# A change to a kernel

A Trainium2 kernel in Tile for eight cores. Each change is traced through the code before it is run; then its result is given, and at the end why.

## The inputs

From the reference program:

~~~python
kernel_name = 'mk_adaln_d1_jaxref_r8_cde214'
_drawn_inputs = setup_float32
def setup_float32(seed: int=0):
    np.random.seed(seed)
    _w = jnp.asarray
    def _L0_attn_setup():
        import math
        import jax, jax.numpy as jnp
        import numpy as np
        N_HEADS = 16
        D_EMBED = 128
        key = jax.random.key(0)
        ks = jax.random.split(key, 5)
        b, l, d = (2, 256, D_EMBED)
        return {'x': jax.random.normal(ks[0], (b, l, d), dtype=jnp.float32), 'w_in': jax.random.normal(ks[1], (3 * d, d), dtype=jnp.float32) * 0.02, 'b_in': jax.random.normal(ks[2], (3 * d,), dtype=jnp.float32) * 0.02, 'w_out': jax.random.normal(ks[3], (d, d), dtype=jnp.float32) * 0.02, 'b_out': jax.random.normal(ks[4], (d,), dtype=jnp.float32) * 0.02}
    _L0_attn_in = _L0_attn_setup()
    def _L0_ffn_setup():
        import jax, jax.numpy as jnp
        import numpy as np
        B, S, D, E, F = (2, 256, 128, 14, 256)
        key = jax.random.key(0)
        k = jax.random.split(key, 4)
        h = jax.random.normal(k[0], (B, S, D), dtype=jnp.float32)
        router_w = jax.random.normal(k[1], (D, E), dtype=jnp.float32) * 0.02
        w1 = jax.random.uniform(k[2], (E, D, F), dtype=jnp.float32, minval=-1.0, maxval=1.0) * float(np.sqrt(6.0 / D))
        w2 = jax.random.uniform(k[3], (E, F, D), dtype=jnp.float32, minval=-1.0, maxval=1.0) * float(np.sqrt(6.0 / F))
        b1 = jnp.zeros((E, F), dtype=jnp.float32)
        b2 = jnp.zeros((E, D), dtype=jnp.float32)
        return {'h': h, 'router_w': router_w, 'w1': w1, 'b1': b1, 'w2': w2, 'b2': b2}
    _L0_ffn_in = _L0_ffn_setup()
    _L0_c = _w((lambda *s: np.random.randn(*s).astype(np.float32) * 0.05)(32, 128))
    _L0_wmod = _w((lambda *s: np.random.randn(*s).astype(np.float32) * 0.05)(128, 6 * 128) * 128 ** (-0.5))
    _d = {'L0_attn_x': _L0_attn_in['x'], 'L0_attn_w_in': _L0_attn_in['w_in'], 'L0_attn_b_in': _L0_attn_in['b_in'], 'L0_attn_w_out': _L0_attn_in['w_out'], 'L0_attn_b_out': _L0_attn_in['b_out'], 'L0_ffn_router_w': _L0_ffn_in['router_w'], 'L0_ffn_w1': _L0_ffn_in['w1'], 'L0_ffn_b1': _L0_ffn_in['b1'], 'L0_ffn_w2': _L0_ffn_in['w2'], 'L0_ffn_b2': _L0_ffn_in['b2'], 'L0_c': _L0_c, 'L0_wmod': _L0_wmod}
    _x0 = _d['L0_attn_x']
    _d['L0_attn_x'] = jax.random.normal(jax.random.fold_in(jax.random.key(0), 1), (32, 256, 128), dtype=_x0.dtype)
    del _x0
    return _d
def setup_float32(seed=0):
    import zlib
    import numpy as np
    out = dict(_drawn_inputs(seed))
    spreads = {'L0_ffn_b1': (0.0, 2.0), 'L0_ffn_b2': (0.0, 2.0)}
    factors = {'L0_attn_w_in': 4.175, 'L0_attn_b_in': 8.0, 'L0_attn_w_out': 4.152, 'L0_attn_b_out': 8.0}
    for name, (base, spread) in spreads.items():
        noise = np.random.default_rng([zlib.crc32(name.encode()), seed]).standard_normal(out[name].shape)
        drawn = base * np.exp(spread * noise) if base else spread * noise
        out[name] = jnp.asarray(drawn.astype(out[name].dtype))
    for name, factor in factors.items():
        out[name] = (out[name] * factor).astype(out[name].dtype)
    return out
def setup_inputs():
    return {k: jnp.asarray(v).astype(jnp.bfloat16) for k, v in setup_float32(0).items()}
~~~

## The kernel

This version passes the check below. Lines that stand in the diff are not repeated here, as marked.

~~~python
# ... lines 1 to 4 stand in the diff
I32 = mybir.dt.int32
ALU = mybir.AluOpType
ACT = mybir.ActivationFunctionType
AX = mybir.AxisListType
ET = mybir.EngineType
NB = 4
E = 14
CAP = 48
S = E * CAP
KP = 112
KT = S // KP
W2 = 2 * CAP
CH = [(0, 5), (5, 10), (10, 14)]
# ... lines 18 to 40 stand in the diff
    return {"L0_attn_x": (cores, None, None), "L0_c": (cores, None)}
def kernel(tc, ins, outs):
    nc = tc.nc
    V, A, P, T = nc.vector, nc.scalar, nc.gpsimd, nc.tensor
    out = outs[0]
    x_d, c_d, wmod_d = ins["L0_attn_x"], ins["L0_c"], ins["L0_wmod"]
    w_in_d, b_in_d = ins["L0_attn_w_in"], ins["L0_attn_b_in"]
    w_out_d, b_out_d = ins["L0_attn_w_out"], ins["L0_attn_b_out"]
    rw_d, w1_d, b1_d = ins["L0_ffn_router_w"], ins["L0_ffn_w1"], ins["L0_ffn_b1"]
    w2_d, b2_d = ins["L0_ffn_w2"], ins["L0_ffn_b2"]
    with (
        tc.sbuf_pool(name="const", bufs=1) as cp,
        tc.psum_pool(name="banks", bufs=1) as pp,
    ):
        phys = [pp.tile([128, 512], F32, name=f"bank{i}") for i in range(8)]
        made = [0]
        def bank(dt=F32):
            p = phys[BANKS[made[0]] if made[0] < len(BANKS) else made[0] % 7]
            made[0] += 1
            return p[:] if dt == F32 else p[:].bitcast(dt)
        def sb(shape, dt, name):
            return cp.tile(shape, dt, name=name)
# ... lines 63 to 70 stand in the diff
        wout = sb([128, 128], BF16, "wout")
        win = sb([128, 3, 128], BF16, "win")
        binc = sb([128, 3], BF16, "binc")
        bout = sb([128, 1], BF16, "bout")
        rw = sb([128, E], BF16, "rw")
        w1 = sb([128, E, 128, 2], BF16, "w1")
        w2 = sb([128, E, 2, 128], BF16, "w2")
        b1 = sb([128, 256], BF16, "b1")
        b2 = sb([E, 128], BF16, "b2")
        def load_x(h):
            nc.sync.dma_start(
                out=x_sb[:, 2 * h : 2 * h + 2, :].rearrange("p b (j d) -> p b j d", j=2),
                in_=x_d[2 * h : 2 * h + 2].rearrange("b (p j) d -> p b j d", j=2),
            )
        nc.sync.dma_start(out=ct[:], in_=c_d[:, :].rearrange("b d -> d b"))
        load_x(0)
        nc.sync.dma_start(out=wmod[:], in_=wmod_d[:, :])
        nc.sync.dma_start(out=wout[:], in_=w_out_d[:, :])
        nc.sync.dma_start(out=win[:], in_=w_in_d[:, :].rearrange("(k p) d -> p k d", p=128))
        load_x(1)
        nc.sync.dma_start(out=binc[:], in_=b_in_d[:].rearrange("(k p) -> p k", p=128))
        nc.sync.dma_start(out=bout[:], in_=b_out_d[:].rearrange("(p o) -> p o", o=1))
        nc.sync.dma_start(out=rw[:], in_=rw_d[:, :])
        V.memset(b1[:], 0.0)
        nc.sync.dma_start(out=b1[0:E], in_=b1_d[:, :])
        nc.sync.dma_start(out=b2[:], in_=b2_d[:, :])
        for lo, hi in CH:
            nc.sync.dma_start(
                out=w1[:, lo:hi].rearrange("d e f i -> d e (f i)"), in_=w1_d[lo:hi].rearrange("e d f -> d e f"))
            nc.sync.dma_start(
                out=w2[:, lo:hi].rearrange("f e i d -> f e (i d)"),
                in_=w2_d[lo:hi].rearrange("e (f i) d -> f e (i d)", i=2))
# ... lines 103 to 109 stand in the diff
        cen = sb([128, 128], F32, "cen")
        pick = sb([128, 3, 16, 8], BF16, "pick")
        rwf = sb([128, E], F32, "rwf")
        desc = sb([128, E], F32, "desc")
        base = sb([1, E], BF16, "base")
        upper = sb([128, 128], BF16, "upper")
        iota_s = sb([128, S], FP16, "iota_s")
        iota_p = sb([128, KT], F32, "iota_p")
        op(V=lambda: V.memset(ones[:], 1.0))
        op(V=lambda: V.memset(onesf[:], 1.0))
        op(V=lambda: V.memset(eps[:], 1e-5))
        op(A=lambda: A.activation(warm[:, 0:1], onesf[:, 0:1], ACT.Tanh))
        def diagonal(t, src):
            return P.affine_select(t[:], src[:], [[1, 128]], ALU.is_equal, 0.0, base=0, channel_multiplier=-1)
        op(P=lambda: diagonal(ident, ones))
        for k in range(3):
            op(P=lambda k=k: P.affine_select(
                pick[:, k], ones[:].rearrange("p (h i) -> p h i", h=16),
                [[24, 16], [1, 8]], ALU.is_equal, 0.0, base=16 - 128 * k, channel_multiplier=-1))
        op(P=lambda: diagonal(identf, onesf))
        op(P=lambda: P.tensor_scalar(cen[:], identf[:], -1.0 / 128, None, ALU.add))
        op(P=lambda: P.tensor_copy(rwf[:], rw[:]))
        def iota(t, step, n, first, chan):
            return P.iota(t[:], [[step, n]], base=first, channel_multiplier=chan, allow_small_or_imprecise_dtypes=True)
        op(P=lambda: iota(desc, -1, E, E, 0))
        op(P=lambda: iota(base, CAP, E, 0, 0))
        op(P=lambda: P.affine_select(upper[:], ones[:], [[1, 128]], ALU.is_gt, 0.0, base=0, channel_multiplier=-1))
        op(P=lambda: iota(iota_s, 1, S, 0, 0))
        op(P=lambda: iota(iota_p, KP, KT, 0, 1))
        op(P=lambda: P.tensor_copy(identh[:], identf[:]))
        SA, CA1, SB, CB1 = range(4)
        th = sb([128, NB], F32, "th")
        hilo = sb([128, 2, NB], BF16, "hilo")
        sc = sb([128, NB], F32, "sc")
        op(A=lambda: A.activation(th[:], ct[:], ACT.Tanh, scale=0.5))
        op(A=lambda: A.activation(warm[:, 1:2], onesf[:, 0:1], ACT.Sqrt))
        op(V=lambda: V.scalar_tensor_tensor(hilo[:, 0, :], th[:], 1.0, ct[:], ALU.add, ALU.mult))
        op(V=lambda: V.scalar_tensor_tensor(sc[:], th[:], 1.0, ct[:], ALU.add, ALU.mult))
        op(V=lambda: V.tensor_tensor(hilo[:, 1, :], sc[:], hilo[:, 0, :], ALU.subtract))
        pm = [bank(), bank()]
        def mod_matmul(n, blk):
            o = pm[n > 1][:, n * NB : (n + 1) * NB]
            lhs = wmod[:, blk * 128 : (blk + 1) * 128]
            return [T.matmul(o, lhs, hilo[:, i, :], start=(i == 0), stop=(i == 1)) for i in range(2)]
        op(T=lambda: mod_matmul(0, 2) + mod_matmul(1, 5))
        op(T=lambda: mod_matmul(2, 0) + mod_matmul(3, 1) + mod_matmul(4, 3) + mod_matmul(5, 4))
        g2 = pm[0][:, 0 : 2 * NB]
        sgn = sb([128, 2 * NB], F32, "sgn")
        mag = sb([128, 2 * NB], F32, "mag")
        hg = sb([128, 2 * NB], F32, "hg")
        gb = sb([128, NB], F32, "gb")
        mod = sb([128, 4, NB], F32, "mod")
        op(V=lambda: V.tensor_scalar(sgn[:], g2, 0.0, 0.5, ALU.is_ge, ALU.subtract))
        op(V=lambda: V.tensor_tensor(mag[:], g2, sgn[:], ALU.mult))
        op(V=lambda: V.scalar_tensor_tensor(hg[:], mag[:], 0.25, sgn[:], ALU.max, ALU.mult))
        op(V=lambda: V.tensor_scalar(mod[:].rearrange("p k b -> p (k b)"), pm[1][:, 2 * NB : 6 * NB], 0.5, None,
                                     ALU.mult))
        op(V=lambda: V.tensor_scalar(mod[:, 1:4:2], mod[:, 1:4:2], 1.0, None, ALU.add))
        op(V=lambda: V.tensor_scalar(gb[:], hg[:, NB : 2 * NB], 2.0, None, ALU.mult))
        wot = sb([128, 128], BF16, "wot")
        wv = sb([128, 129], BF16, "wv")
# ... lines 171 to 185 stand in the diff
                               start=(k == 0), stop=False) for k in range(3)])
        op(T=lambda: [T.matmul(pv[:, 128:129], pick[:, k].rearrange("p h i -> p (h i)"), binc[:, k : k + 1],
                               start=False, stop=(k == 2)) for k in range(3)])
        copy(wv[:], pv[:, 0:129])
        op(T=lambda: [T.matmul(pgg[:, 0:129], wot[:], wv[:], start=True, stop=True)])
# ... lines 191 to 199 stand in the diff
                pe[:, 0:256], gmat[:], diag[:, 2 * h : 2 * h + 2].rearrange("p b d -> p (b d)"),
# ... lines 201 to 216 stand in the diff
        op(V=lambda: V.tensor_tensor(b2g[:], pb2[:, 0:E].unsqueeze(1).broadcast_to([128, NB, E]),
                                     gb[:].unsqueeze(2).broadcast_to([128, NB, E]), ALU.mult))
        x1 = sb([128, NB * 2, 128], F32, "x1")
        xn2b = sb([128, NB * 2, 128], BF16, "xn2b")
        slots = sb([128, NB * 2], F32, "slots")
# ... lines 222 to 228 stand in the diff
            for t in range(4):
                op(V=lambda t=t: V.bn_stats(st[:, t], src(t)))
            for t in range(4):
                op(V=lambda t=t: V.bn_aggr(mv[:, t], st[:, t]))
            op(A=lambda: A.activation(r[:], mv[:, :, 1], ACT.Sqrt, bias=eps[:]))
            op(V=lambda: V.reciprocal(r[:], r[:]))
            op(V=lambda: V.scalar_tensor_tensor(nm[:], mv[:, :, 0], -1.0, r[:], ALU.mult, ALU.mult))
            return r, nm
        def attention(h):
# ... lines 238 to 280 stand in the diff
            mask = sb([128, 4, E], BF16, f"mask{h}")
            mx, slh = sb([128, 4], F32, f"mx{h}"), sb([128, 4], FP16, f"slh{h}")
            cols = slice(4 * h, 4 * h + 4)
# ... lines 284 to 290 stand in the diff
            op(V=lambda: V.scalar_tensor_tensor(eq[:], d[:], 0.0, dsc, ALU.is_ge, ALU.mult))
            op(V=lambda: V.tensor_reduce(m2[:, cols], eq[:], AX.X, ALU.max))
            op(V=lambda: V.tensor_tensor(mask[:], dsc, m2[:, cols].unsqueeze(2).broadcast_to([128, 4, E]),
                                         ALU.is_equal))
            pr = bank()[:, 0 : 4 * E].rearrange("p (t e) -> p t e", e=E)
            op(T=lambda: [T.matmul(pr, ones[0:1, :], base[:].unsqueeze(1).broadcast_to([1, 4, E]),
                                   start=True, stop=False)])
            op(T=lambda: [T.matmul(pr, upper[:], mask[:], start=False, stop=False),
                          T.matmul(pr[:, 1:4:2], ones[:], mask[:, 0:4:2], start=False, stop=True)])
            op(T=lambda: [T.matmul(pcnt[:, (2 * h) * E : (2 * h + 2) * E].rearrange("p (g e) -> p g e", g=2),
# ... lines 301 to 414 stand in the diff
                    V.tensor_scalar(lowm[:], q[:], float(S), MISS, ALU.is_lt, ALU.mult)
# ... lines 416 to 428 stand in the diff
                for step in steps:
                    if step == "W":
                        T.matmul(phys[7][:, 0:256], ones[:], onesf[:].bitcast(BF16), start=True, stop=True)
                    else:
                        ops[int(step[:-1])][step[-1]]()
        plan = PLAN.split()
        cut = plan.index("X")
        issue(plan[:cut])
        overflow()
        issue(plan[cut + 1 :])
        with tc.collective(replica_groups=[list(range(8))], shared_outs=[t[:] for t in every], sems=NB) as cc:
            for b in range(NB):
                inc = cc.remote_dma_broadcast_einops(
                    every[b][:], x2[b][:], remote_sem=cc.sems[b], repeat="R p f -> S p R f")
                cc.wait_inc(cc.sems[b], inc, acquire=[every[b][:]])
        ov = out.rearrange("(r b) (p j) d -> b p r (j d)", b=NB, j=2)
        for b in range(NB):
            nc.sync.dma_start(out=ov[b], in_=every[b][:])
~~~

## The check

Each version is built for the chip and then run in the instruction-level simulator with its race detector on. The run must end, and the outputs must be finite and agree with the reference within bounds. A version can fail by a data race, a semaphore race, a deadlock, NaN or inf, wrong values, a read of memory that it has not written, or a refusal by the build. The simulator fills memory that was never written with NaN and refuses most reads of bytes that still belong to an earlier tile. Tile gives a tile its slot at its first write; tiles of one tag take their slots in the order in which the code first writes them, while other ready work may be reordered; a deadlock over slots is found when the kernel is built.

## Change 1, to the kernel above

~~~diff
--- before.py
+++ after.py
@@ -1,4 +1,4 @@
-from concourse import mybir
+from concourse import bass, mybir
 F32 = mybir.dt.float32
 BF16 = mybir.dt.bfloat16
 FP16 = mybir.dt.float16
@@ -18,23 +18,24 @@
 MISS = 8192.0
 ROUNDS = -(-256 // CAP)
 PLAN = """
-0V 2V 1V W W W 7P W 18A 5P W W 8P W 6P W W 4P 9P 59V 57T 3A 17A 60V 14P 20V 19V 56T 62V 21V 61V 22T 13P 66V 63V
-23T 65V 16P 64V 24V 32T 12P 67A 25V 11P 27V 15P 86V 80T 68V 28V 90V 69V 33T 84V 81T 10P 71A 70V 131T 30T W 88V
-83V W 72A W 26V W 48V W 40V 34A 42V 73A 74T 43V W 87V 31A 49V 41V 77T 75A 85V 35T W W 78V W 36A 89V 37V 44T 29V
-91A 38V 46T 39V 45A 58T 92V 47A 82T 93V 76T 96V 95A 94V 79T 104A 97V 50T 109V 106A 98T 110V 101T 113V 111V 51A
-52T 99A 108V 105T 115V 114V 112V 102A 107T 116A 53A 123A 117V 100T 118V 124V 103T 119A 125V 147V 54T 170T 143A W
-126V W 148V 145A 127V 144T 152V 150V 120A 128V 154V 151V 122A 146T 129V 55V 130V 121A 149V 132T 133T 162A W 153V
-134V W W 135V W 155A W 188V W 156V 190V 189T 194V 191T 163V 136V 196V 195T 137A 192A 164V 193V 197T 182T 165V
-198A 138V W 157V 166V W 159V 199A 206T 160V 158A 167V 139V 222T 207A 168V 213T 140V 176A 169V 141V 223A 177V
-171T 172T 142V 215T 214A 178V 173V 183A 220T 179V 174V 186V 208T 216A 243V 249V 221A 244T 245V 209A 250T 251V
-203V 246T 161A 187V 202V 217T 247A 248V 252T 219V 224T 254A 218V 210T 225V 253A 226V 277T 212V 261T 278A 200V
-270T 205V 262A 204V 263T 175V 211V 271A 180V 184T 201V 264A 227T 181V 235T 185A 275T 236A 265T 258V X 276A 267V
-228A 259V 237T 266V 229T 279T 256V 230A 260V 268T 238V 281V 231T 269A 280V 233T 255V 232V 272T 234V 257V 239T
-273V 241T 274V 282T 240V 284T 242V 290T 285A 283V 292T 291V 293A 286T 288T 287V 294T 289V 296T 295V 297V
+0V 2V 1V W W W 6P W 18A 5P W W 7P W 4P W W 8P 13P 73V 64T 3A 14P 17A 70V 65T 77V 72V 66T 71V 9P 76V 74V 30T 75V
+19V 20V 11P 67V 15P 32T 16P 78A 21V 12P 31A 140V 131T 79V 23T 139V 22T 144V 33T 80V 133T 10P 143V 27V 81P 83A
+84V 119T W 24V 34V W 134A 82P 25V 28V 91T 137V 35T 48P 26V 138V 92A 87T 41P 37V W 40V 36V 88A 42P 50T 141V 142V
+38V 43P 44T 29V 145A 39V 68T 55V 135T 45A 49P 53V 69T 146V 46T 56V 54V 93T 147V 57V 89T 47A 51T 148P 97V 107A
+58T 95V 85T 106A 149P 86T 96V 98V 59A 52A 132T 99V 150P 100V 136T 102V 101V 154T 60V 151P 103A 186T 90T 155A 94T
+152T 104V 153T 112V 105V 158T 113V 110P 109A 157T 156T 114V 61T W 159A 108P 115V W 162V W 116V 173A 111P 163V
+160T 117V 161T 167V W 166V 174A 118V 164V 120T 165V 121T W 122V W 168V W 169V 123V W 62V W 170A 204V W W 206V
+205T 210V 207T 171V 212V 211T 179V 63A 172V 209A 124V 213T 180V 175P 178V 198T 181V 208A 176P 215V W W 177P 214A
+W 182V 238T 183V 192A 199A 184V 222T 193P 185V 239A 194V 187T 219P 236T 223A 189V 218V 229T 190V 237A 216V 224T
+125A 263V 230A 265V 264T 217P 257V 225A 266T 259V 258T 191V 126V 195V 127V 260T 196V 200T 220P 128V 262A 261V
+231T 268A 129V 240T 197V 130V 267A 226T 241V 221P 232A 242V 289T 227V 201A 284T 228V 290A 282T 273V 285A 274V
+270P 291T 271V 283A 233T 292A 286T 235V 269P 275T 234V 288V 250T 276A 287V 243T 252V 277T 251V 272P 244V 293T
+245V 278A 188T 246T 295V 279T 294V 202V 247T 203V 280V 253T X 249V 248V 255V 296T 281V 254T 297A 298V 303T 256V
+299T 304A 305V 300T 306T 302V 307T 301V 309V 308V
 """
 BANKS = [
-    2, 3, 6, 4, 6, 4, 6, 6, 0, 0, 1, 0, 4, 2, 3, 4, 0, 5, 4, 6, 5, 4, 5, 1, 4, 3, 4, 6, 5, 1, 4, 6, 3, 3, 0, 0, 0,
-    5, 6, 5, 0, 4, 1, 4, 1, 1, 1, 0, 1, 6, 1, 6, 0, 0, 1, 1,
+    3, 2, 3, 4, 3, 3, 6, 4, 4, 3, 6, 0, 1, 2, 6, 4, 6, 2, 5, 0, 6, 4, 4, 3, 1, 3, 0, 6, 2, 0, 5, 0, 0, 5, 5, 2, 3,
+    3, 5, 4, 3, 3, 5, 5, 5, 6, 3, 1, 1, 2, 2, 2, 3, 2, 1, 1, 5, 1, 1, 2, 2,
 ]
 def input_shard_spec():
     cores = ("core_a", "core_b", "hbm")
@@ -63,8 +64,6 @@
         ops = []
         def op(**variants):
             ops.append(variants)
-        def now(**variants):
-            next(iter(variants.values()))()
         ct = sb([128, NB], BF16, "ct")
         x_sb = sb([128, NB, 256], BF16, "x_sb")
         wmod = sb([128, 768], BF16, "wmod")
@@ -103,7 +102,7 @@
         ones = sb([128, 128], BF16, "ones")
         onesf = sb([128, 128], F32, "onesf")
         eps = sb([128, 1], F32, "eps")
-        warm = sb([128, 2], F32, "warm")
+        warm = sb([128, 3], F32, "warm")
         ident = sb([128, 128], BF16, "ident")
         identf = sb([128, 128], F32, "identf")
         identh = sb([128, 128], FP16, "identh")
@@ -171,15 +170,21 @@
         gmat = sb([128, 128], BF16, "gmat")
         kcol = sb([128, 1], F32, "kcol")
         kcolb = sb([128, 1], BF16, "kcolb")
-        ccol = sb([128, NB], F32, "ccol")
+        kcoll = sb([128, 1], BF16, "kcoll")
         diag = sb([128, NB, 128], BF16, "diag")
         wb = sb([128, NB, 128], BF16, "wb")
         pwt, pv, pgg = bank(BF16), bank(), bank()
         def copy(dst, src):
             op(A=lambda: A.copy(dst, src), V=lambda: V.tensor_copy(dst, src))
+        def both(fn):
+            op(V=lambda: fn(V), P=lambda: fn(P))
         def affine(dst, src, scale, bias):
             op(A=lambda: A.activation(dst, src, ACT.Identity, bias=bias, scale=scale),
                V=lambda: V.tensor_scalar(dst, src, scale, bias, ALU.mult, ALU.add))
+        def affine3(dst, src, scale, bias):
+            op(A=lambda: A.activation(dst, src, ACT.Identity, bias=bias, scale=scale),
+               V=lambda: V.tensor_scalar(dst, src, scale, bias, ALU.mult, ALU.add),
+               P=lambda: P.tensor_scalar(dst, src, scale, bias, ALU.mult, ALU.add))
         op(T=lambda: [T.transpose(pwt[:, 0:128], wout[:], ident[:])])
         copy(wot[:], pwt[:, 0:128])
         op(T=lambda: [T.matmul(pv[:, 0:128], pick[:, k].rearrange("p h i -> p (h i)"), win[:, k, :],
@@ -191,9 +196,9 @@
         copy(gmat[:], pgg[:, 0:128])
         op(V=lambda: V.tensor_tensor(kcol[:], pgg[:, 128:129], bout[:], ALU.add))
         op(V=lambda: V.tensor_copy(kcolb[:], kcol[:]))
-        op(V=lambda: V.tensor_scalar(ccol[:], hg[:, 0:NB], kcol[:], 2.0, ALU.mult, ALU.mult))
+        op(V=lambda: V.tensor_tensor(kcoll[:], kcol[:], kcolb[:], ALU.subtract))
         for b in range(NB):
-            op(V=lambda b=b: V.tensor_scalar(diag[:, b], ident[:], hg[:, b : b + 1], 2.0, ALU.mult, ALU.mult))
+            both(lambda e, b=b: e.tensor_scalar(diag[:, b], ident[:], hg[:, b : b + 1], 2.0, ALU.mult, ALU.mult))
         for h in range(2):
             pe = bank()
             op(T=lambda h=h, pe=pe: [T.matmul(
@@ -201,16 +206,29 @@
                 start=True, stop=True)])
             copy(wb[:, 2 * h : 2 * h + 2].rearrange("p b d -> p (b d)"), pe[:, 0:256])
         rwb = sb([128, 2, NB, E], F32, "rwb")
-        rwc = sb([128, 2, NB, E], F32, "rwc")
+        rwt = sb([128, NB, E], F32, "rwt")
+        gr = sb([128, NB, E], F32, "gr")
+        rc2, gr2, wr2 = (sb([128, 2, NB, E], BF16, n) for n in ("rc2", "gr2", "wr2"))
         for k, row in enumerate((CB1, SB)):
-            op(V=lambda k=k, row=row: V.tensor_tensor(
+            both(lambda e, k=k, row=row: e.tensor_tensor(
                 rwb[:, k], rwf[:].unsqueeze(1).broadcast_to([128, NB, E]),
                 mod[:, row].unsqueeze(2).broadcast_to([128, NB, E]), ALU.mult))
-        prw = bank()
-        for k, m in enumerate((cen, onesf)):
-            op(T=lambda k=k, m=m: [T.matmul(prw[:, k * NB * E : (k + 1) * NB * E], m[:],
-                                            rwb[:, k].rearrange("p b e -> p (b e)"), start=True, stop=True)])
-            copy(rwc[:, k].rearrange("p b e -> p (b e)"), prw[:, k * NB * E : (k + 1) * NB * E])
+        prw, prt, pwr = bank()[:, 0 : NB * E], bank()[:, 0 : NB * E], bank()[:, 0 : NB * E]
+        def be(ap):
+            return ap.rearrange("p b e -> p (b e)")
+        op(T=lambda: [T.matmul(prw, cen[:], be(rwb[:, 0]), start=True, stop=True)])
+        op(T=lambda: [T.matmul(prt, onesf[:], be(rwb[:, 1]), start=True, stop=True)])
+        copy(be(rwt[:]), prt)
+        copy(be(rc2[:, 0]), prw)
+        op(V=lambda: V.tensor_tensor(be(rc2[:, 1]), prw, be(rc2[:, 0]), ALU.subtract))
+        ga2 = hg[:, 0:NB].unsqueeze(2).broadcast_to([128, NB, E])
+        prw3 = prw.rearrange("p (b e) -> p b e", e=E)
+        op(V=lambda: V.scalar_tensor_tensor(gr[:], prw3, 2.0, ga2, ALU.mult, ALU.mult))
+        copy(gr2[:, 0], gr[:])
+        op(V=lambda: V.tensor_tensor(gr2[:, 1], gr[:], gr2[:, 0], ALU.subtract))
+        op(T=lambda: [T.matmul(pwr, gmat[:], be(gr2[:, k]), start=(k == 0), stop=(k == 1)) for k in range(2)])
+        copy(be(wr2[:, 0]), pwr)
+        op(V=lambda: V.tensor_tensor(be(wr2[:, 1]), pwr, be(wr2[:, 0]), ALU.subtract))
         b2g = sb([128, NB, E], F32, "b2g")
         pb2 = bank(BF16)
         op(T=lambda: [T.transpose(pb2[:, 0:E], b2[:], ident[0:E, 0:E])])
@@ -222,7 +240,7 @@
         m2 = sb([128, NB * 2], F32, "m2")
         slotb = sb([128, NB, 256], FP16, "slotb")
         wgt = sb([128, NB * 2], F32, "wgt")
-        pcnt = bank()
+        pcnt = phys[7][:, 256:512]
         def norm_stats(tag, src):
             st, mv = sb([128, 4, 6], F32, tag + "s"), sb([128, 4, 2], F32, tag + "m")
             r, nm = sb([128, 4], F32, tag + "r"), sb([128, 4], F32, tag + "n")
@@ -238,43 +256,46 @@
             xs = x_sb[:, 2 * h : 2 * h + 2].rearrange("p b (j d) -> p (b j) d", j=2)
             xn = sb([128, 4, 128], BF16, f"xn{h}")
             ht = sb([128, 2, 256], BF16, f"ht{h}")
-            px, pxt, pt = bank(), bank(), bank(BF16)
-            op(T=lambda: [T.matmul(px, ident[:], xs.rearrange("p t d -> p (t d)"), start=True, stop=False)])
-            op(T=lambda: [T.matmul(pxt[:, t * 128 : (t + 1) * 128], xs[:, t], ident[:], start=(t == 0), stop=False)
-                          for t in range(4)])
-            op(T=lambda: [T.matmul(px.rearrange("p (g j d) -> p g j d", g=2, j=2), kcolb[:].broadcast_to([128, 128]),
-                                   diag[:, 2 * h : 2 * h + 2].unsqueeze(2).broadcast_to([128, 2, 2, 128]),
-                                   start=False, stop=False)])
+            px, pxt, pts = [bank(), bank()], bank(BF16), [bank(BF16), bank(BF16)]
+            xt = sb([128, 4, 128], BF16, f"xt{h}")
+            pl = bank()[:, 0 : 4 * E].rearrange("p (t e) -> p t e", e=E)
+            for g in range(2):
+                op(T=lambda g=g: [T.matmul(px[g][:, 0:256], ident[:], x_sb[:, 2 * h + g], start=True, stop=False)])
+            op(T=lambda: [T.transpose(pxt[:, t * 128 : (t + 1) * 128], xs[:, t], ident[:]) for t in range(4)])
+            copy(xt[:].rearrange("p t d -> p (t d)"), pxt[:, 0:512])
+            for g in range(2):
+                op(T=lambda g=g: [T.matmul(
+                    px[g][:, 0:256].rearrange("p (j d) -> p j d", j=2), kcolb[:].broadcast_to([128, 128]),
+                    diag[:, 2 * h + g].unsqueeze(1).broadcast_to([128, 2, 128]), start=False, stop=False)])
             r, nm = norm_stats(f"l1{h}", lambda t: xs[:, t])
             for t in range(4):
-                affine(xn[:, t], xs[:, t], r[:, t : t + 1], nm[:, t : t + 1])
+                affine3(xn[:, t], xs[:, t], r[:, t : t + 1], nm[:, t : t + 1])
+            pair = slice(2 * h, 2 * h + 2)
+            op(T=lambda: [T.matmul(pl.rearrange("p (g j) e -> p g j e", g=2), kk[:].broadcast_to([128, 128]),
+                                   gr2[:, m, pair].unsqueeze(2).broadcast_to([128, 2, 2, E]),
+                                   start=(n == 0), stop=False)
+                          for n, (kk, m) in enumerate(((kcolb, 0), (kcoll, 0), (kcolb, 1)))])
+            op(T=lambda: [T.matmul(pl[:, t], xt[:, t], rc2[:, m, 2 * h + t // 2], start=False, stop=False)
+                          for t in range(4) for m in range(2)])
             for g in range(2):
                 b = 2 * h + g
-                op(T=lambda g=g: [T.transpose(pt[:, t * 128 : (t + 1) * 128], xn[:, t], ident[:])
-                                  for t in range(2 * g, 2 * g + 2)])
-                affine(ht[:, g], pt[:, g * 256 : (g + 1) * 256], mod[:, CA1, b : b + 1], mod[:, SA, b : b + 1])
-                def late(g=g, b=b):
-                    done = [T.matmul(px[:, t * 128 : (t + 1) * 128], ht[:, g, (t % 2) * 128 : (t % 2 + 1) * 128],
-                                     wb[:, b], start=False, stop=(t == 3)) for t in range(2 * g, 2 * g + 2)]
-                    return done + [T.matmul(pxt[:, g * 256 : (g + 1) * 256], wb[:, b], ht[:, g],
-                                            start=False, stop=(g == 1))]
-                op(T=late)
-            return px, pxt
-        def route(h, px, pxt):
-            x1t = sb([128, 4, 128], F32, f"x1t{h}")
-            pl = bank()[:, 0 : 4 * E].rearrange("p (t e) -> p t e", e=E)
+                op(T=lambda g=g: [T.transpose(pts[g][:, j * 128 : (j + 1) * 128], xn[:, 2 * g + j], ident[:])
+                                  for j in range(2)])
+                affine(ht[:, g], pts[g][:, 0:256], mod[:, CA1, b : b + 1], mod[:, SA, b : b + 1])
+                op(T=lambda g=g, b=b: [
+                    T.matmul(px[g][:, j * 128 : (j + 1) * 128], ht[:, g, j * 128 : (j + 1) * 128],
+                             wb[:, b], start=False, stop=(j == 1)) for j in range(2)])
+                op(T=lambda g=g, b=b: [
+                    T.matmul(pl[:, t], ht[:, g, (t % 2) * 128 : (t % 2 + 1) * 128], wr2[:, m, b],
+                             start=False, stop=(t == 3 and m == 1)) for t in range(2 * g, 2 * g + 2) for m in range(2)])
+            return px, pl
+        def route(h, px, pl):
+            r, nm = norm_stats(f"l2{h}", lambda t: px[t // 2][:, (t % 2) * 128 : (t % 2 + 1) * 128])
             for g in range(2):
-                b = 2 * h + g
-                dst = x1t[:, 2 * g : 2 * g + 2].rearrange("p t d -> p (t d)")
-                src = pxt[:, g * 256 : (g + 1) * 256]
-                op(A=lambda dst=dst, src=src, b=b: A.activation(dst, src, ACT.Identity, bias=ccol[:, b : b + 1]),
-                   V=lambda dst=dst, src=src, b=b: V.tensor_scalar(dst, src, ccol[:, b : b + 1], None, ALU.add))
-                op(T=lambda g=g, b=b: [T.matmul(pl[:, t], x1t[:, t], rwc[:, 0, b], start=True, stop=True)
-                                       for t in range(2 * g, 2 * g + 2)])
-            r, nm = norm_stats(f"l2{h}", lambda t: px[:, t * 128 : (t + 1) * 128])
+                copy(x1[:, 4 * h + 2 * g : 4 * h + 2 * g + 2].rearrange("p t d -> p (t d)"),
+                     px[g][:, 0:256])
             for t in range(4):
-                affine(xn2b[:, 4 * h + t], px[:, t * 128 : (t + 1) * 128], r[:, t : t + 1], nm[:, t : t + 1])
-            copy(x1[:, 4 * h : 4 * h + 4].rearrange("p t d -> p (t d)"), px)
+                affine3(xn2b[:, 4 * h + t], x1[:, 4 * h + t], r[:, t : t + 1], nm[:, t : t + 1])
             lg, d = sb([128, 4, E], F32, f"lg{h}"), sb([128, 4, E], F32, f"d{h}")
             lh = sb([128, 4, E], F32, f"lh{h}")
             eq, rm = sb([128, 4, E], F32, f"eq{h}"), sb([128, 4, E], F32, f"rm{h}")
@@ -284,7 +305,7 @@
             op(V=lambda: V.tensor_tensor(lg[:], pl, r[:].unsqueeze(2).broadcast_to([128, 4, E]), ALU.mult))
             op(V=lambda: V.tensor_tensor(
                 lh[:].rearrange("p (g j) e -> p g j e", g=2), lg[:].rearrange("p (g j) e -> p g j e", g=2),
-                rwc[:, 1, 2 * h : 2 * h + 2].unsqueeze(2).broadcast_to([128, 2, 2, E]), ALU.add))
+                rwt[:, 2 * h : 2 * h + 2].unsqueeze(2).broadcast_to([128, 2, 2, E]), ALU.add))
             op(V=lambda: V.tensor_reduce(mx[:], lh[:], AX.X, ALU.max))
             op(V=lambda: V.tensor_tensor(d[:], lh[:], mx[:].unsqueeze(2).broadcast_to([128, 4, E]), ALU.subtract))
             dsc = desc[:].unsqueeze(1).broadcast_to([128, 4, E])
@@ -301,114 +322,114 @@
                                    ones[:], mask[:, j:4:2], start=(j == 0), stop=(j == 1)) for j in range(2)])
             op(V=lambda: V.tensor_tensor(rm[:], pr, mask[:], ALU.mult))
             op(V=lambda: V.tensor_reduce(slots[:, cols], rm[:], AX.X, ALU.add))
-            op(V=lambda: V.tensor_copy(slh[:], slots[:, cols]))
+            both(lambda e: e.tensor_copy(slh[:], slots[:, cols]))
             td, den = sb([128, 4, E], F32, f"td{h}"), sb([128, 4, E], F32, f"den{h}")
             inv, ex = sb([128, 4, E], F32, f"inv{h}"), sb([128, 4, E], F32, f"ex{h}")
             wsum = sb([128, 4], F32, f"wsum{h}")
             op(A=lambda: A.activation(td[:], d[:], ACT.Tanh, scale=0.5))
-            op(V=lambda: V.tensor_scalar(den[:], td[:], -1.0, 1.0, ALU.mult, ALU.add))
+            both(lambda e: e.tensor_scalar(den[:], td[:], -1.0, 1.0, ALU.mult, ALU.add))
             op(V=lambda: V.reciprocal(inv[:], den[:]))
             op(V=lambda: V.scalar_tensor_tensor(ex[:], td[:], 1.0, inv[:], ALU.add, ALU.mult))
             op(V=lambda: V.tensor_reduce(wsum[:], ex[:], AX.X, ALU.add))
             op(V=lambda: V.reciprocal(wgt[:, cols], wsum[:]))
             return slh
-        def slot_rows(op, h, slh):
+        def slot_rows(slh, dst):
+            n = dst.shape[1] // 128
             pq = bank()
             op(T=lambda: [T.matmul(pq[:, t * 128 : (t + 1) * 128], slh[:, t : t + 1].broadcast_to([128, 128]),
-                                   identh[:], start=True, stop=True) for t in range(4)])
-            dst = slotb[:, 2 * h : 2 * h + 2].rearrange("p b t -> p (b t)")
-            op(A=lambda: A.copy(dst, pq), V=lambda: V.tensor_copy(dst, pq))
-        def experts(op, h, slot, tag, finish):
-            xg = sb([128, E, 2, CAP], BF16, f"xg{tag}")
-            yt = sb([128, 2, E, CAP], BF16, f"yt{tag}")
-            for g in range(2):
-                b = 2 * h + g
+                                   identh[:], start=True, stop=True) for t in range(n)])
+            copy(dst, pq[:, 0 : n * 128])
+        def experts(groups, rows, tag, finish):
+            ng = len(groups)
+            w = ng * CAP
+            xg = sb([128, E, ng, CAP], BF16, f"xg{tag}")
+            yt = sb([128, ng, E, CAP], BF16, f"yt{tag}")
+            for g, (xin, slot, cb1, sbias, gbc, b2c) in enumerate(groups):
                 pg = [bank(), bank()]
                 for j in range(2):
-                    t = 2 * b + j
                     oh = sb([128, S], BF16, f"oh{tag}{g}{j}")
-                    op(V=lambda oh=oh, t=t: V.tensor_scalar(oh[:], iota_s[:], slot[:, t : t + 1], None, ALU.is_equal))
-                    op(T=lambda oh=oh, t=t, j=j, pg=pg: [
-                        T.matmul(pg[i][:, 0 : S // 2], xn2b[:, t], oh[:, i * (S // 2) : (i + 1) * (S // 2)],
+                    both(lambda e, oh=oh, j=j, slot=slot: e.tensor_scalar(
+                        oh[:], iota_s[:], slot[:, j : j + 1], None, ALU.is_equal))
+                    op(T=lambda oh=oh, j=j, pg=pg, xin=xin: [
+                        T.matmul(pg[i][:, 0 : S // 2], xin[:, j], oh[:, i * (S // 2) : (i + 1) * (S // 2)],
                                  start=(j == 0), stop=(j == 1)) for i in range(2)])
                 for i in range(2):
-                    src = pg[i][:, 0 : S // 2].rearrange("p (e r) -> p e r", r=CAP)
-                    dst = xg[:, 7 * i : 7 * i + 7, g]
-                    op(A=lambda dst=dst, src=src, b=b: A.activation(
-                           dst, src, ACT.Identity, bias=mod[:, SB, b : b + 1], scale=mod[:, CB1, b : b + 1]),
-                       V=lambda dst=dst, src=src, b=b: V.tensor_scalar(
-                           dst, src, mod[:, CB1, b : b + 1], mod[:, SB, b : b + 1], ALU.mult, ALU.add))
+                    affine(xg[:, 7 * i : 7 * i + 7, g], pg[i][:, 0 : S // 2].rearrange("p (e r) -> p e r", r=CAP),
+                           cb1, sbias)
             ohts = []
             for k in range(KT):
-                oht = sb([128, 512], BF16, f"oht{tag}{k}")
-                op(V=lambda oht=oht, k=k: V.tensor_scalar(
-                    oht[0:KP], slotb[0:KP, 2 * h : 2 * h + 2].rearrange("p b t -> p (b t)"),
-                    iota_p[0:KP, k : k + 1], None, ALU.is_equal))
+                oht = sb([128, ng * 256], BF16, f"oht{tag}{k}")
+                both(lambda e, oht=oht, k=k: e.tensor_scalar(
+                    oht[0:KP], rows[0:KP], iota_p[0:KP, k : k + 1], None, ALU.is_equal))
                 ohts.append(oht)
             for c, (lo, hi) in enumerate(CH):
-                n = (hi - lo) * W2
-                gl = sb([128, 2, 5 * W2], BF16, f"gl{tag}{c}")
+                n = (hi - lo) * w
+                gl = sb([128, 2, 5 * w], BF16, f"gl{tag}{c}")
                 for i in range(2):
                     ph = bank()
                     def up(i=i, ph=ph, lo=lo, hi=hi, n=n):
                         done = [T.matmul(ph[:, 0:n], b1[:].rearrange("e (f i) -> e f i", i=2)[:, :, i],
-                                         ident[:, lo:hi].unsqueeze(2).broadcast_to([128, hi - lo, W2]),
+                                         ident[:, lo:hi].unsqueeze(2).broadcast_to([128, hi - lo, w]),
                                          start=True, stop=False)]
                         return done + [
-                            T.matmul(ph[:, (e - lo) * W2 : (e - lo + 1) * W2], w1[:, e, :, i],
+                            T.matmul(ph[:, (e - lo) * w : (e - lo + 1) * w], w1[:, e, :, i],
                                      xg[:, e].rearrange("p g r -> p (g r)"), start=False, stop=(e == hi - 1))
                             for e in range(lo, hi)]
                     op(T=up)
                     op(A=lambda i=i, ph=ph, gl=gl, n=n: A.activation(gl[:, i, 0:n], ph[:, 0:n], ACT.Gelu))
                 pyt = bank()
                 op(T=lambda pyt=pyt, gl=gl, lo=lo, hi=hi: [
-                    T.matmul(pyt[:, (e - lo) * W2 : (e - lo + 1) * W2], w2[:, e, i],
-                             gl[:, i, (e - lo) * W2 : (e - lo + 1) * W2], start=(i == 0), stop=(i == 1))
+                    T.matmul(pyt[:, (e - lo) * w : (e - lo + 1) * w], w2[:, e, i],
+                             gl[:, i, (e - lo) * w : (e - lo + 1) * w], start=(i == 0), stop=(i == 1))
                     for e in range(lo, hi) for i in range(2)])
-                pv4 = pyt[:, 0:n].rearrange("p (e g r) -> p e g r", g=2, r=CAP)
-                for g in range(2):
-                    b = 2 * h + g
-                    op(V=lambda g=g, b=b, pv4=pv4, lo=lo, hi=hi: V.scalar_tensor_tensor(
-                        yt[:, g, lo:hi], pv4[:, :, g], gb[:, b : b + 1],
-                        b2g[:, b, lo:hi].unsqueeze(2).broadcast_to([128, hi - lo, CAP]), ALU.mult, ALU.add))
-            for g in range(2):
+                pv4 = pyt[:, 0:n].rearrange("p (e g r) -> p e g r", g=ng, r=CAP)
+                for g, (xin, slot, cb1, sbias, gbc, b2c) in enumerate(groups):
+                    op(V=lambda g=g, pv4=pv4, lo=lo, hi=hi, gbc=gbc, b2c=b2c: V.scalar_tensor_tensor(
+                        yt[:, g, lo:hi], pv4[:, :, g], gbc,
+                        b2c[:, lo:hi].unsqueeze(2).broadcast_to([128, hi - lo, CAP]), ALU.mult, ALU.add))
+            for g in range(ng):
                 ptr = bank(BF16).rearrange("p (k d) -> p k d", d=128)
                 ys = sb([128, KT, 128], BF16, f"ys{tag}{g}")
                 yf = yt[:, g].rearrange("p e r -> p (e r)")
-                for ks in (range(0, KT // 2), range(KT // 2, KT)):
-                    k0, k1 = ks[0], ks[-1] + 1
-                    op(T=lambda ks=ks, ptr=ptr, yf=yf: [
-                        T.transpose(ptr[0:KP, k], yf[:, k * KP : (k + 1) * KP], ident[:]) for k in ks])
-                    dst, src = ys[0:KP, k0:k1], ptr[0:KP, k0:k1]
-                    op(A=lambda dst=dst, src=src: A.copy(dst, src), V=lambda dst=dst, src=src: V.tensor_copy(dst, src))
+                op(T=lambda ptr=ptr, yf=yf: [
+                    T.transpose(ptr[0:KP, k], yf[:, k * KP : (k + 1) * KP], ident[:]) for k in range(KT)])
+                for k0, k1 in ((0, KT // 2), (KT // 2, KT)):
+                    copy(ys[0:KP, k0:k1], ptr[0:KP, k0:k1])
                 pcm = bank()
                 for j in range(2):
                     op(T=lambda g=g, j=j, pcm=pcm, ys=ys: [
                         T.matmul(pcm[:, j * 128 : (j + 1) * 128],
                                  ohts[k][0:KP, g * 256 + j * 128 : g * 256 + (j + 1) * 128], ys[0:KP, k],
                                  start=(k == 0), stop=(k == KT - 1)) for k in range(KT)])
-                    finish(op, 2 * (2 * h + g) + j, pcm[:, j * 128 : (j + 1) * 128])
+                for j in range(2):
+                    finish(2 * g + j, pcm[:, j * 128 : (j + 1) * 128])
         every = [sb([128, 8, 256], BF16, f"every{b}") for b in range(NB)]
         x2 = [sb([128, 256], BF16, f"x2_{b}") for b in range(NB)]
-        def output(op, t, src):
+        def output(t, src):
             dst = x2[t // 2][:, (t % 2) * 128 : (t % 2 + 1) * 128]
             op(V=lambda: V.scalar_tensor_tensor(dst, src, wgt[:, t : t + 1], x1[:, t], ALU.mult, ALU.add))
-        att = [attention(h) for h in range(2)]
-        slhs = [route(h, *att[h]) for h in range(2)]
+        op(A=lambda: A.activation(warm[:, 2:3], onesf[:, 0:1], ACT.Gelu))
+        slhs = [route(h, *attention(h)) for h in range(2)]
+        rows = [slotb[:, 2 * h : 2 * h + 2].rearrange("p b t -> p (b t)") for h in range(2)]
         for h in range(2):
-            slot_rows(op, h, slhs[h])
+            slot_rows(slhs[h], rows[h])
         over = sb([128, 1], I32, "over")
         most = sb([128, 1], F32, "most")
         op(V=lambda: V.tensor_reduce(most[:], pcnt[:, 0 : NB * E], AX.X, ALU.max))
         op(V=lambda: V.tensor_scalar(over[:], most[:], float(CAP), None, ALU.is_gt))
         for h in range(2):
-            experts(op, h, slots, f"_{h}", output)
+            experts([(xn2b[:, 2 * b : 2 * b + 2], slots[:, 2 * b : 2 * b + 2], mod[:, CB1, b : b + 1], mod[:, SB, b : b + 1],
+                      gb[:, b : b + 1], b2g[:, b]) for b in (2 * h, 2 * h + 1)], rows[h], f"_{h}",
+                    lambda t, src, h=h: output(4 * h + t, src))
         def overflow():
             flag = nc.values_load(over[0:1, 0:1], min_val=0, max_val=1)
             with tc.If(flag > 0):
                 cur, q = sb([128, NB * 2], F32, "cur"), sb([128, NB * 2], F32, "q")
                 lowm, live = sb([128, NB * 2], F32, "lowm"), sb([128, NB * 2], F32, "live")
-                rows = [sb([128, 4], FP16, f"rows{h}") for h in range(2)]
+                xin, slot = sb([128, 2, 128], BF16, "xin"), sb([128, 2], F32, "slot")
+                slot16, row = sb([128, 2], FP16, "slot16"), sb([128, 256], FP16, "row")
+                cols, b2c = sb([128, 3], F32, "cols"), sb([128, E], F32, "b2c")
+                sums, wg = sb([128, 2, 128], F32, "sums"), sb([128, 2], F32, "wg")
                 V.tensor_copy(cur[:], slots[:])
                 with tc.For_i(0, ROUNDS):
                     V.scalar_tensor_tensor(q[:], m2[:], float(CAP), cur[:], ALU.mult, ALU.add)
@@ -416,13 +437,26 @@
                     V.tensor_scalar(live[:], q[:], float(S + CAP), MISS, ALU.is_ge, ALU.mult)
                     V.tensor_tensor(live[:], live[:], lowm[:], ALU.add)
                     V.tensor_tensor(live[:], live[:], cur[:], ALU.add)
-                    def add(op, t, src):
-                        V.scalar_tensor_tensor(x1[:, t], src, wgt[:, t : t + 1], x1[:, t], ALU.mult, ALU.add)
-                    for h in range(2):
-                        V.tensor_copy(rows[h][:], live[:, 4 * h : 4 * h + 4])
-                        slot_rows(now, h, rows[h])
-                        experts(now, h, live, f"r{h}", add)
                     V.tensor_scalar(cur[:], cur[:], -float(CAP), None, ALU.add)
+                    with tc.For_i(0, NB) as b:
+                        two = bass.ds(b * 2, 2)
+                        V.tensor_copy(xin[:], xn2b[:, two])
+                        V.tensor_copy(slot[:], live[:, two])
+                        V.tensor_copy(slot16[:], live[:, two])
+                        for n, src in enumerate((mod[:, CB1], mod[:, SB], gb[:])):
+                            V.tensor_copy(cols[:, n : n + 1], src[:, bass.ds(b, 1)])
+                        V.tensor_copy(b2c[:], b2g[:, bass.ds(b, 1)].rearrange("p o e -> p (o e)"))
+                        V.tensor_copy(wg[:], wgt[:, two])
+                        V.tensor_copy(sums[:], x1[:, two])
+                        def add(t, src):
+                            op(V=lambda: V.scalar_tensor_tensor(
+                                sums[:, t], src, wg[:, t : t + 1], sums[:, t], ALU.mult, ALU.add))
+                        start = len(ops)
+                        slot_rows(slot16, row[:])
+                        experts([(xin, slot, cols[:, 0:1], cols[:, 1:2], cols[:, 2:3], b2c)], row, "r", add)
+                        for step in ops[start:]:
+                            next(iter(step.values()))()
+                        V.tensor_copy(x1[:, two], sums[:])
                 V.memset(wgt[:], 0.0)
         def issue(steps):
             with tc.manual_schedule(engines={ET.PE, ET.Activation, ET.DVE, ET.Pool, ET.SP}):
~~~

### Trace

1. Diff in order.
 - Imports `bass`.
 - New `PLAN`, and `BANKS` with 61 entries.
 - `now` dropped; `warm` widened to 3 columns.
 - `ccol` replaced by `kcoll`.
 - `both` and `affine3` add Pool variants.
 - `prw`, `prt`, `pwr` become three banks; new `rwt`, `gr`, `rc2`, `gr2`, `wr2`.
 - `pcnt` moves to `phys[7][:, 256:512]`.
 - `attention` uses two `px` banks, a transposed copy `xt`, and accumulates logits in `pl`; `route` loses `x1t`.
 - `experts` takes a list of groups.
 - Overflow becomes a nested loop over `b` with `bass.ds` slices.

2. Are op numbers and bank count consistent? Setup is 0–29, folding 30–62, the Gelu warm-up 63. `attention(0)` is 64–94, `route(0)` 95–130, the second pair 131–197, `slot_rows` 198–201, overflow test 202–203, experts 204–256 and 257–309. The plan ends at 309 with `301V 309V 308V`. Bank calls: 11 in setup, 7 per attention+route (14), 2 for rows, 17 per experts call (34). That is 61, equal to the table.

3. Could two live values share a bank? Walk each one.
 - Bank 3: `pwt` 30T/31A, `pm[0]` 22T/24V/25V, `pgg` 35T/36V/37V, `pe` 44T/45A, `pwr` 58T/59A/60V, `pl` of h=1 152T to 179V, `pq` 198T/199A, 236T/237A, 264T–267A, 284T/285A, 233T/235V/234V, 243T, 246T, 247T. Each reader stands before the next writer.
 - Bank 4: `pv` 32T/33T/34V, 91T/92A, `prw` 50T with readers 55V, 53V, 54V, then `prt` 51T/52A, 154T/155A, 158T/159A, 240T. Disjoint.
 - Bank 6: 133T/134A, 87T/88A, 46T/47A, `pl` 85T, 86T, 90T, 94T with reader 112V, then 61T/62V, 205T–208A, 258T.
 - Bank 2: 66T/67V, 23T/27V, `pr` 119T–122V, 205T–209A, 231T/232A, 282T/283A, 286T/288V/287V, 277T/278A, 279T/280V/281V, 303T, 306T, 307T.

4. The others.
 - Bank 0: 64T to 95V, 96V, 106A; 132T to 164V, 165V, 174A; 211T/213T/214A; 222T/223A; 224T/225A; 200T/201A.
 - Bank 1: 65T to 97V, 98V, 107A; 186T to 189V; 264T/266T/268A; 289T/290A; 291T/292A; 275T/276A; 296T; 299T, 300T.
 - Bank 5: 131T to 162V, 163V, 173A; 211T–215V; 238T/239A; 229T/230A; 258T–261V; 226T/227V/228V; 250T/251V/252V; 293T/295V/294V; 253T.
 No overlap appears, so no foreign `start` clears a live group's bits.

5. Does moving `pcnt` beside the W scratch in bank 7 lose counts? W writes columns 0–255 with `start=True`, which by the Trainium skill's PSUM page clears written bits over the whole bank but leaves data. The two count matmuls, `start=(j == 0)` then j=1, are in one op, so no W falls between them. h=0 uses columns 0–27 and h=1 uses 28–55. 202V reads after 121T and 188T, and no W follows. Both views belong to one tile, `phys[7]`, so Tile orders the engines there.

6. Is the accumulation into `pl` whole? The first `kk` matmul, `start=(n == 0)`, covers all 56 columns. Everything else has `start=False` and adds. Order for h=0: 85T, 86T, 90T, 94T, then 112V; for h=1: 152T, 153T, 157T, 161T, then 179V. Sources for 85T: 38V, 39V, 56V, 57V, all earlier. For 86T: 67V, 53V, 54V. For 90T: 88A, 59A, 60V. For `px[0]`: 64T start, 68T, 89T stop, then 95V and 106A; `px[1]` runs 65T, 69T, 93T, then 97V, 107A.

7. Does the algebra hold? `wb[d',d] = gmat[d,d']·2hg[d]`, so attention's share of a logit is `ht` times `gmat`ᵀ(2·hg·rwc). `gr` is `prw·2·hg` and `pwr` is `matmul(gmat, gr2)`, exactly that matrix. The constant term is kcol·gr, given by pairs (hi,hi), (lo,hi), (hi,lo); only lo·lo is missing, a product of two bf16 residues. Input `x` is bf16, so `xt` is exact. `rwt` holds the ones-matrix product formerly in `rwc[:, 1]`. Weights now bypass rounding of `wb`, and the hi/lo split keeps logits near fp32 weights.

8. Can Pool touch PSUM through `both` or `affine3`? `diag` reads `ident` and `hg`; `rwb` reads `rwf` and `mod`; `affine3` reads `xs` or `x1`, with `r` and `nm`; the others read `slots`, `td`, `iota_s`, `iota_p`, `slotb`. All are SBUF. `route` normalises from `x1` rather than `px`, and 106A, 107A precede 109A and 110P, while 104V, 105V precede them too. VectorE ops on `prw` and `pwr` have one PSUM input each, within the skill's limit.

9. Are the moved reads written first? 48P reads `mod[:, CB1]` after 28V and `rwf` after 10P. 23T follows 21V. 204V follows 123V. 216V follows 199A; 269P follows 201A. 238T, early, needs expert columns 10–13 of `xg`, written by 209A and 215V, both before it. Statistics: 77V reads `st[:,3]` from 73V; 144V follows 140V. All close.

10. What does X do to values live across it? The four h=0 outputs 248, 249, 255, 256 and h=1's 301, 302, 308, 309 all stand after X. If the branch runs, `wgt` becomes 0, `x1` already holds the sum, and finite clobbered banks are multiplied by 0. `over` is written by 203V before X; `wgt` by 130V and 197V.

11. Overflow shapes: one group gives `w`=48, chunk 5·48=240, `gl` [128,2,240], `oht` [128,256], `row` giving n=2, `finish` indices 0 and 1 in `sums` [128,2,128]. `live` is computed before `cur` is lowered, and `cur` is not read in the inner loop. `ops[start:]` holds only steps added in this trip's trace. Bank numbers continue as `made % 7`, beginning 61%7=5, 6, 0, 1, and never reach 7. First trip `b`=0 reads tiles 0–1, last `b`=3 reads 6–7, inside 8. The sum of all rounds returns by `V.tensor_copy(x1[:, two], sums[:])`.

12. SBUF: `x1t` goes, 2 × 2 KiB; `xt` adds 2 × 1 KiB, and the overflow tiles halve in width. Growth is not a concern.

13. The riskiest access is the logit accumulation in shared banks 6 and 3. It closes by `start=(n == 0)` over all 56 columns with 112V before 61T and 179V before 198T. Next is bank 7, closed by the single-op count pair. No fault was found; the remaining doubt is the builder's treatment of the dynamic slices and small routing margins. The forecast is a pass.

Verdict before the run: it passes the check (chance of passing: 85 in 100).

### Result

The version passed the check.

## Why change 1 passed

A near version read memory that it had not written, or went out of bounds:

~~~text
concourse.bass_interp.WorkerFailure: Worker process crashed during simulation: 1 (exit code 1), 2 (exit code 1), 4 (exit code 1), 6 (exit code 1), 7 (exit code 1)
Worker 1 raised RuntimeError: Attempt to read data for psum tensor bank7_107 (id: 8) accessed memory that's uninitialized
(The other workers' errors are in this exception's `raised`, and on stderr.)
~~~

From that version to this one (the hunks that bear on the fault; 2 others are left out):

~~~diff
--- before.py
+++ after.py
@@ -19,22 +19,22 @@
 ROUNDS = -(-256 // CAP)
 PLAN = """
-1V 0V 2V 198V W 199V W W 4P W 11P 18A 13P W 7P W W 6P W 5P W 8P 70V 64T 3A 17A 12P 71V 14P 74V 117T 20V 75V 65T
-68V 19V 9P 69V 30T 21V 72V 182T 73V 23T 66V 16P 76A 32T 15P 31V 27V 77V 129T 133V 78V 28V 33T 137V 10P 22T 82A
-81V 130T 80P 24V W 134V 34A 25V 79P 131A 48V 35T 26V 89T 136V W 41P 138V 36A 135V 85T 90A 140V 40P W 37V 139V
-86V 50T 49P 141A 44T 38V 43P 29V 61T 53A 142V 67T 55V 45A 42P 143V W 54V 144V 147A 87T 145P 56V 91T 39V 46T 62V
-132T 57V 105A 146P 94V 150T 47A 93V 148T 149T 98V 104A 151V 154T 95V 155A 83T 96V 152T 99V 84T 97V 100V 58T 169A
-158V 51T 159V 59A 101A 162V 60V 156T 52A 163V 102V 88T 160V 170A 153T 92T 161V 157T W 110V W 164V W 165V 111V W
-103V 166A W 112V W 106A 107P W 167V W 113V W 175V 109P W 114V W 176V W 115V 108P W 177V 116V 178V 168V 118T 119T
-179V W 173P 120V W 180V W 63A 172A 121V W 181V 200V 122P 174A 183T 184T 194T 202V 123A 201T 185V 188A 206V 195A
-203T 186V 171V 255P 207T 187V 253V 204A 196T 208V 254T 205A 259V 209T 261V 197A 212V 260T 211V 210A 262T 270P
-256T 267V 268V 227T 189V 257A 215V 217V 232T 228A 265V 269P 220T 124V 190V 258A 225T 125V 233A 264V 234T 221A
-218T 266P 226A 126V 191V 127V 192V 235A 285T 128V 193V 219A 229T 286A 236T 214P 231V 263A 222T 230V 237V 280T
-224V 271T 216P 223V 281A 273T 238V 272A 239T 274A 287T 241V 213P 275T 240V 288A 246T 277V 289T 276V 248A 278T
-247V 291V 242T 290V 279A 243T X 245V 244V 282T 249T 283V 250T 284V 292T 251V 299T 252V 294A 293V W 300V 301A
-295T 296T 302T 297V 303T 298V 304V 305V
+0V 2V 1V W W W 6P W 18A 5P W W 7P W 4P W W 8P 13P 73V 64T 3A 14P 17A 70V 65T 77V 72V 66T 71V 9P 76V 74V 30T 75V
+19V 20V 11P 67V 15P 32T 16P 78A 21V 12P 31A 140V 131T 79V 23T 139V 22T 144V 33T 80V 133T 10P 143V 27V 81P 83A
+84V 119T W 24V 34V W 134A 82P 25V 28V 91T 137V 35T 48P 26V 138V 92A 87T 41P 37V W 40V 36V 88A 42P 50T 141V 142V
+38V 43P 44T 29V 145A 39V 68T 55V 135T 45A 49P 53V 69T 146V 46T 56V 54V 93T 147V 57V 89T 47A 51T 148P 97V 107A
+58T 95V 85T 106A 149P 86T 96V 98V 59A 52A 132T 99V 150P 100V 136T 102V 101V 154T 60V 151P 103A 186T 90T 155A 94T
+152T 104V 153T 112V 105V 158T 113V 110P 109A 157T 156T 114V 61T W 159A 108P 115V W 162V W 116V 173A 111P 163V
+160T 117V 161T 167V W 166V 174A 118V 164V 120T 165V 121T W 122V W 168V W 169V 123V W 62V W 170A 204V W W 206V
+205T 210V 207T 171V 212V 211T 179V 63A 172V 209A 124V 213T 180V 175P 178V 198T 181V 208A 176P 215V W W 177P 214A
+W 182V 238T 183V 192A 199A 184V 222T 193P 185V 239A 194V 187T 219P 236T 223A 189V 218V 229T 190V 237A 216V 224T
+125A 263V 230A 265V 264T 217P 257V 225A 266T 259V 258T 191V 126V 195V 127V 260T 196V 200T 220P 128V 262A 261V
+231T 268A 129V 240T 197V 130V 267A 226T 241V 221P 232A 242V 289T 227V 201A 284T 228V 290A 282T 273V 285A 274V
+270P 291T 271V 283A 233T 292A 286T 235V 269P 275T 234V 288V 250T 276A 287V 243T 252V 277T 251V 272P 244V 293T
+245V 278A 188T 246T 295V 279T 294V 202V 247T 203V 280V 253T X 249V 248V 255V 296T 281V 254T 297A 298V 303T 256V
+299T 304A 305V 300T 306T 302V 307T 301V 309V 308V
 """
 BANKS = [
-    5, 5, 3, 6, 6, 5, 6, 6, 6, 0, 2, 0, 2, 2, 5, 2, 1, 3, 2, 2, 6, 5, 4, 1, 1, 5, 2, 4, 3, 3, 6, 5, 4, 4, 4, 3, 0,
-    0, 0, 0, 0, 2, 6, 0, 2, 5, 4, 3, 3, 2, 2, 0, 5, 4, 4, 4, 4, 0, 0,
+    3, 2, 3, 4, 3, 3, 6, 4, 4, 3, 6, 0, 1, 2, 6, 4, 6, 2, 5, 0, 6, 4, 4, 3, 1, 3, 0, 6, 2, 0, 5, 0, 0, 5, 5, 2, 3,
+    3, 5, 4, 3, 3, 5, 5, 5, 6, 3, 1, 1, 2, 2, 2, 3, 2, 1, 1, 5, 1, 1, 2, 2,
 ]
 def input_shard_spec():
@@ -257,13 +257,15 @@
             xn = sb([128, 4, 128], BF16, f"xn{h}")
             ht = sb([128, 2, 256], BF16, f"ht{h}")
-            px, pxt, pts = bank(), bank(BF16), [bank(BF16), bank(BF16)]
+            px, pxt, pts = [bank(), bank()], bank(BF16), [bank(BF16), bank(BF16)]
             xt = sb([128, 4, 128], BF16, f"xt{h}")
             pl = bank()[:, 0 : 4 * E].rearrange("p (t e) -> p t e", e=E)
-            op(T=lambda: [T.matmul(px, ident[:], xs.rearrange("p t d -> p (t d)"), start=True, stop=False)])
+            for g in range(2):
+                op(T=lambda g=g: [T.matmul(px[g][:, 0:256], ident[:], x_sb[:, 2 * h + g], start=True, stop=False)])
             op(T=lambda: [T.transpose(pxt[:, t * 128 : (t + 1) * 128], xs[:, t], ident[:]) for t in range(4)])
             copy(xt[:].rearrange("p t d -> p (t d)"), pxt[:, 0:512])
-            op(T=lambda: [T.matmul(px.rearrange("p (g j d) -> p g j d", g=2, j=2), kcolb[:].broadcast_to([128, 128]),
-                                   diag[:, 2 * h : 2 * h + 2].unsqueeze(2).broadcast_to([128, 2, 2, 128]),
-                                   start=False, stop=False)])
+            for g in range(2):
+                op(T=lambda g=g: [T.matmul(
+                    px[g][:, 0:256].rearrange("p (j d) -> p j d", j=2), kcolb[:].broadcast_to([128, 128]),
+                    diag[:, 2 * h + g].unsqueeze(1).broadcast_to([128, 2, 128]), start=False, stop=False)])
             r, nm = norm_stats(f"l1{h}", lambda t: xs[:, t])
             for t in range(4):
~~~

The new plan could most easily break at the overflow test. It reads the routing counts in `pcnt = phys[7][:, 256:512]`, columns that only the two count ops write.

In this version those ops are 121T and 188T. The reader `V.tensor_reduce(most[:], pcnt[:, 0 : NB * E], AX.X, ALU.max)` is 202V. The plan runs `188T 246T 295V 279T 294V 202V 247T 203V` and only later X, with 121T far earlier, so all 56 columns are written before the read.

The near version has one `px` matmul and one `kcolb` op per half, so each attention is two ops shorter. Its count ops are therefore 119T and 184T, and its reduction is 198V. Its plan begins `1V 0V 2V 198V W`: the reduction is issued fourth, before either count op and before the first W, which fills only columns 0 to 255. The message names a read of uninitialized memory in `bank7`. It does not name the instruction, but 198V fits, being the plan's first step that touches that bank.

The rule comes from the message and the code: PSUM must be written by an instruction that stands earlier in the issued plan than the one that reads it, and tracking dependencies cannot make a reader wait for a writer that is issued later.

On a chip. No chip run of this version is shown, and a pass in the simulator leaves that open.

The trace in hindsight. The forecast was right. Step 5 decided it: "202V reads after 121T and 188T" is exactly the order that the near version lacks, though step 13 ranked the logit accumulation above it.

One false detail stands in step 1: "`prw`, `prt`, `pwr` become three banks". There are three `bank()` calls but two physical banks, since table entries 7, 8 and 9 are 4, 4 and 3. Step 3 has this right, placing `prw` and then `prt` in bank 4. Step 12's "the overflow tiles halve in width" is too broad: `xg`, `yt`, `oht` and `gl` do, but each `oh` tile stays `[128, S]` and each `ys` tile `[128, KT, 128]`.

Recounted and correct are the 310 ops, 61 bank calls and the readers listed in steps 3 and 4.

The pass settles step 13's doubt that the build accepts the dynamic slices, and the routing margins for these inputs. It does not show whether the overflow branch was taken.

To carry over. When a hand-issued plan is renumbered because ops were added or removed, map each reader of a shared PSUM region back to its op number and check that every op writing the values that it reads there stands earlier in the plan.
